# A change to a kernel

A Trainium2 kernel in raw Bass. Each change is traced through the code before it is run; then its result is given, and at the end why.

## The inputs

From the reference program:

~~~python
kernel_name = 'mk_metaformer_d1_conv_nchw768_r4_6ead0f'
~~~

The reference program's inputs, by name, type and shape:

~~~text
x: float32 [8, 192, 16, 16]
L0_conv_Wq: float32 [192, 192]
L0_conv_Wk: float32 [192, 192]
L0_conv_Wv: float32 [192, 192]
L0_conv_Wo_w: float32 [192, 192]
L0_conv_Wo_b: float32 [192]
L0_conv_rel_pos_bias: float32 [12, 225]
L0_conv_rel_coords: int32 [64, 64]
L0_ffn_Ws: float32 [192, 9]
L0_ffn_bs: float32 [9]
L0_ffn_W1: float32 [9, 192, 768]
L0_ffn_b1: float32 [9, 768]
L0_ffn_W2: float32 [9, 768, 192]
L0_ffn_b2: float32 [9, 192]
~~~

## The kernel

This version passes the check below. Parts that the changes do not touch are left out, as marked.

~~~python
from contextlib import ExitStack
import concourse.bass as bass
from concourse import mybir
F32 = mybir.dt.float32
F16 = mybir.dt.float16
I32 = mybir.dt.int32
U32 = mybir.dt.uint32
ALU = mybir.AluOpType
ACT = mybir.ActivationFunctionType
AX = mybir.AxisListType.X
B, C, IMG = 8, 192, 16
WS, NH = 8, 12
HD = C // NH
L = WS * WS
T = 128
NT = B * IMG * IMG // T
TPI = IMG * IMG // T
CH = 96
NE, FF = 9, 768
NF = FF // 128
# ... lines 21 to 32 stand in the diff
S_SCALE = 1.0 / float(HD) ** 0.5
LC = C - 128
TAIL = 128 - LC
HW = C + LC
XW = HW + C + TAIL
ONE = HW + C
# ... lines 39 to 43 left out
def packed_transposes(pe, bank, rows, ident16):
    for block in range(4):
        mm = pe.transpose(bank[:, block, :], rows[:, block * 128:(block + 1) * 128], ident16[:, :])
# ... lines 47 to 51 left out
def build(nc, x, Wq, Wk, Wv, Wo_w, Wo_b, rpb, rel, Ws, bs, W1, b1, W2, b2, out):
# ... lines 53 to 55 left out
    bias_by_head = nc.dram_tensor("bias_by_head", (NH, L, L), F32, kind="Internal").ap()
    with ExitStack() as whole:
# ... lines 58 to 70 left out
        x2 = sbw("x2", [128, NT, C], F32)
# ... lines 72 to 82 left out
        row = sbw("row", [128, NT], U32)
# ... lines 84 to 86 left out
def attention(nc, g):
    (ident, ident16, ones16, w1s, w2s,  x2, xhl, xhT, lg, tri, ltm, eio, kio, jio, xs) = (
        g[n] for n in ("ident", "ident16", "ones16", "w1s", "w2s", "x2", "xhl", "xhT",
                       "lg", "tri", "ltm", "eio", "kio", "jio", "xs"))
    b2s, pid, w1stage, w2stage = (g[n] for n in ("b2s", "pid", "w1stage", "w2stage"))
    x, Wo_b, rpb, rel, Ws, bs, W1, b1, W2, b2 = (
        g[n] for n in ("x", "Wo_b", "rpb", "rel", "Ws", "bs", "W1", "b1", "W2", "b2"))
# ... lines 94 to 98 left out
    SB = 3
    HP = 32
    LG = L // 4
    with ExitStack() as ctx:
        def sb(name, shape, dt):
            return ctx.enter_context(nc.sbuf_tensor(name, shape, dt))
        def pb(name, cols, dt=F32):
            return ctx.enter_context(nc.psum_tensor(name, [128, cols], dt))
        def sem(name):
            return ctx.enter_context(nc.semaphore(name))
        xin = sb("xin", [CH, XI, 2, IMG * IMG], F32)
        xn = sb("xn", [128, C], F32)
# ... lines 111 to 117 stand in the diff
        on = sb("on", [128, C], F32)
        oT = sb("oT", [CH + 1, 2, T], F32)
        xhf = sb("xhf", [128, C], F32)
        bias = sb("bias", [128, NH * L], F32)
# ... lines 122 to 133 stand in the diff
        rden = sb("rden", [128, NH], F32)
        zeros = xhT[:, NT - 2:, :, :].rearrange("p t b n -> p (t b n)")[:, 0:FF]
        HL = L // 2
        idx = [xhl[:, :, :].rearrange("p t c -> p (t c)")[:, 0:2 * HL * L].bitcast(I32),
            x2[:, :, :].rearrange("p t c -> p (t c)")[:, NT * C - HL * L:NT * C].bitcast(I32)]
        room = xhT[:, :, :, :].rearrange("p t b n -> p (t b n)").bitcast(F32)
        tab = room[0:NH, 0:2 * TH]
# ... lines 141 to 148 left out
        hot = w2flat[0:TH, HOT_E * per_e:HOT_E * per_e + 2 * L * L].rearrange("p (k l m) -> p k l m", k=2, l=L)
        away = sc[:, :, :].rearrange("p s c -> p (s c)").bitcast(F16)[:, 0:2 * HL * L].rearrange(
            "p (i c) -> p i c", i=2)
        bias_rows = pT[:, :, :, :].rearrange("p s n q -> p (s n q)")[:, 0:2 * 8 * L].rearrange(
# ... lines 153 to 157 left out
        p_qk = pb("p_qk", 512)
        p_v = pb("p_v", 512)
        p_s = pb("p_s", 1024)
# ... lines 161 to 166 left out
        tab_loaded = sem("tab_loaded")
# ... lines 168 to 170 left out
        consts0 = sem("consts0")
# ... lines 172 to 175 left out
        wt_kept = sem("wt_kept")
# ... lines 177 to 180 left out
        bias_kept = sem("bias_kept")
# ... lines 182 to 199 left out
        rstd1 = sem("rstd1")
        xn_ready = sem("xn_ready")
        xnT_mm = sem("xnT_mm")
# ... lines 203 to 209 left out
        s_biased = sem("s_biased")
# ... lines 211 to 225 left out
        rstd2 = sem("rstd2")
        xh_ready = sem("xh_ready")
        xh_hi = sem("xh_hi")
        xh_lo = sem("xh_lo")
# ... lines 230 to 233 left out
        PE_PROGRAM = (("x_to_tokens", 0), ("project_values", 1), ("weights_to_keys_1", 4),
                      ("output_projection", 5), ("xh_to_channels", 7), ("project", 1), ("scores", 2),
                      ("attend", 4), ("logits", 7), ("normed_to_channels", 0),
                      ("weights_to_keys_0", 3), ("attended_to_channels", 4))
        ACT_PROGRAM = (("keep_x", 0), ("keep_attendedT", 5), ("keep_values_0", 1), ("split", 0),
# ... lines 239 to 245 stand in the diff
        STEPS = NT + 1 + max(lag for program in (PE_PROGRAM, ACT_PROGRAM, DVE_PROGRAM, POOL_PROGRAM)
                             for _, lag in program)
        QUARTERS = 4 * (NE - 1)
        FIRST_SPLIT = 2
        STEPS = max(STEPS, FIRST_SPLIT + QUARTERS // 2)
        BIAS_BANKS = (p_s[:, 0:512], p_s[:, 512:1024])
# ... lines 252 to 258 stand in the diff
            for name, lag in program:
                if name == "split":
                    if 0 <= quarter < QUARTERS:
                        split(quarter // 4, (0, 2, 1, 3)[quarter % 4])
                        quarter += 1
                elif 0 <= step - lag < NT:
                    by_name[name](step - lag)
# ... lines 266 to 272 left out
        def _(sp):
# ... lines 274 to 282 left out
            def bias_to_queries():
                sp.wait_ge(bias_kept, 2)
                for j in range(4):
                    sp.dma_start(bias_by_head[:, j * LG:(j + 1) * LG, :].rearrange("h l m -> h (l m)"),
                                 bias_rows[HP * j:HP * j + NH, :, :].rearrange("h b c -> h (b c)")
                                 ).then_inc(bias_stored, 16)
                sp.wait_ge(bias_stored, 16 * 4)
                for w in range(2):
                    sp.dma_start(bias[w * L:(w + 1) * L, :].rearrange("l (h m) -> l h m", h=NH),
                                 bias_by_head.rearrange("h l m -> l h m")).then_inc(bias_ready, 16)
            image(0)
            for m in range(4):
                sp.dma_start(watt[:, m, :, :],
# ... lines 296 to 304 stand in the diff
                sp.dma_start(wsr[place:place + 1, BIAS, :], bs.unsqueeze(0)).then_inc(small_loaded, 16)
            sp.dma_start(b1stage, b1).then_inc(small_loaded, 16)
            for half in range(2):
                sp.dma_start(b2stage[half * ER:half * ER + NE, :], b2).then_inc(small_loaded, 16)
            image(1)
            sp.wait_ge(consts0, 7)
            sp.dma_start(w1s[LC:128, :, BIAS, :], zeros[LC:128, :].unsqueeze(1).to_broadcast([128 - LC, NE, FF])
# ... lines 312 to 341 left out
        def _(pool):
            pool.memset(ident[:, :], 0.0).then_inc(consts0, 1)
            pool.memset(ident16[:, :], 0.0).then_inc(consts0, 1)
            pool.memset(tri[:, :], 1.0).then_inc(consts0, 1)
            pool.memset(mask8[:, :], 1.0).then_inc(consts0, 1)
            pool.memset(ltm[:, :, :], 1.0).then_inc(consts0, 1)
            pool.memset(zeros, 0.0).then_inc(consts0, 1)
            pool.memset(minus_half[:, :], -0.5).then_inc(consts0, 1)
            pool.wait_ge(consts0, 7)
            for m in (ident, ident16):
                pool.affine_select(out=m[:, :], in_=m[:, :], compare_op=ALU.not_equal, fill=1.0, base=0,
                                   pattern=[[-1, 128]], channel_multiplier=1).then_inc(consts0, 1)
            pool.affine_select(out=tri[:, :], in_=tri[:, :], compare_op=ALU.is_gt, fill=0.0, base=0,
                               pattern=[[1, 128]], channel_multiplier=-1).then_inc(consts0, 1)
# ... lines 356 to 367 stand in the diff
                      allow_small_or_imprecise_dtypes=True).then_inc(consts0, 1)
            pool.iota(kio[:, :], [[T, NT]], base=0, channel_multiplier=0,
                      allow_small_or_imprecise_dtypes=True).then_inc(consts0, 1)
            pool.iota(jio[:, :], [[1, NR]], base=0, channel_multiplier=0,
                      allow_small_or_imprecise_dtypes=True).then_inc(consts0, 1)
# ... lines 373 to 399 stand in the diff
                                   ).then_inc(xh_lo, 1)
            def split_low(e, k):
                if k < 2:
                    pool.wait_ge(w1_scaled, 2 * e + k + 1)
                    c = slice(k * FF // 2, (k + 1) * FF // 2)
                    pool.tensor_tensor(w1s[:, e, LO, c], w1stage[:, HI, c], w1s[:, e, HI, c], ALU.subtract
                                       ).then_inc(w1_lo, 1)
            for step in range(STEPS):
                if step == 4:
                    pool.dma_start(xs[0:NR * T, :].rearrange("(j p) c -> p j c", p=T),
                                   zeros[:, 0:XW].unsqueeze(1).to_broadcast([128, NR, XW])).then_inc(xs_zeroed, 16)
                stages(step, POOL_PROGRAM, (rstd_1, softmax_shift, rstd_2, xh_low), split_low)
        @block.scalar
        def _(act):
            for i in range(2):
                act.dma_start(idx[i], rel.rearrange("l m -> (l m)")[i * HL * L:(i + 1) * HL * L].unsqueeze(0)
                              .to_broadcast([128, HL * L])).then_inc(idx_loaded[i], 16)
            def keep_weights():
                for m, bank in enumerate((p_qk, p_v, p_t[0], p_t[1])):
# ... lines 419 to 426 stand in the diff
            def keep_table():
                act.wait_ge(tab_mm, 1)
                act.activation(tab16[:, :, 0, 0:NH], p_s[0:TH, 0:2 * NH].rearrange("p (k h) -> p k h", k=2), ACT.Copy
                               ).then_inc(small_hi, 1)
            def small_weights():
                act.wait_ge(small_loaded, 16 * 10)
                act.activation(ws16[:, HI:BIAS + 1, :], wsr[:, :, :], ACT.Copy, scale=SF).then_inc(small_hi, 1)
                act.activation(b2s[:, :], b2stage[:, :], ACT.Copy, scale=SF).then_inc(small_hi, 1)
                act.activation(b1hl[:, 0, :], b1stage, ACT.Copy, scale=SF).then_inc(small_hi, 1)
            def away_from_row():
                act.wait_ge(consts, 1)
                for i in range(2):
                    act.wait_ge(idx_loaded[i], 16)
                    act.activation(away[:, i, :], idx[i], ACT.Identity, bias=minus_row[:, 0:1]
                                   ).then_inc(away_ready, 1)
            def keep_bias():
                act.wait_ge(bias_mm, 1)
                for b, bank in enumerate(BIAS_BANKS):
                    act.activation(bias_rows[:, b, :], bank, ACT.Copy).then_inc(bias_kept, 1)
            def keep_x(t):
                act.wait_ge(xT_mm, t + 1)
                act.activation(x2[:, t, :], p_x[:, 0:C], ACT.Copy).then_inc(x_kept, 1)
            def keep_normedT(t):
                act.wait_ge(xnT_mm, t + 1)
# ... lines 451 to 453 left out
                act.activation(xnT[:, t % 2, :, :], p_n[0:CH, 0:2 * T].rearrange("p (k n) -> p k n", k=2),
                               ACT.Copy).then_inc(xnT_ready, 1)
            def keep_queries(t):
# ... lines 457 to 459 left out
                act.activation(q[:, t % 2, :, :], p_qk[:, 0:2 * T].rearrange("p (c n) -> p c n", c=2), ACT.Copy
# ... lines 461 to 463 left out
            def keep_values_0(t):
# ... lines 465 to 469 left out
                act.activation(v2[0:L, t % VB, :, :, 0, 0:HD], values(0), ACT.Copy).then_inc(v_kept[0], 1)
            def exponentials(t):
                act.wait_ge(s_sub, t + 1)
                act.activation(sc[:, t % SB, :], sc[:, t % SB, :], ACT.Exp).then_inc(p_ready, 1)
            def weightsT_0(t):
# ... lines 475 to 477 left out
                act.activation(pT[:, t % 2, 0:3, :], p_t[0][:, 0:3 * T].rearrange("p (n q) -> p n q", n=3), ACT.Copy
                               ).then_inc(pT_kept[0], 1)
            def keep_attendedT(t):
# ... lines 481 to 483 left out
                act.activation(oT[0:CH, :, :], p_n[0:CH, 0:2 * T].rearrange("p (k n) -> p k n", k=2),
                               ACT.Copy).then_inc(oT_ready, 1)
            def xh_high(t):
                act.wait_ge(xh_ready, t + 1)
                act.activation(xhl[:, t, C:HW], xhf[:, 128:C], ACT.Copy)
                act.activation(xhl[:, t, 0:C], xhf[:, :], ACT.Copy).then_inc(xh_hi, 1)
            def keep_xhT(t):
# ... lines 491 to 496 left out
                act.activation(xhT[:, t, :, :], p_n[:, 0:2 * T].bitcast(F16).rearrange("p (b n) -> p b n", b=4),
                               ACT.Copy).then_inc(xhT_ready, 1)
            def split_high(e, k):
                if k < 2:
                    if k == 0:
                        act.wait_ge(w1_loaded, 16 * 3 * (e + 1))
                    c = slice(k * FF // 2, (k + 1) * FF // 2)
                    act.activation(w1s[:, e, HI:MIX + 1, c], w1stage[:, :, c], ACT.Copy, scale=SF).then_inc(w1_hi, 1)
                    act.wait_ge(w1_hi, 2 * e + k + 1)
                    act.activation(w1stage[:, HI, c], w1stage[:, HI, c], ACT.Copy, scale=SF).then_inc(w1_scaled, 1)
                else:
# ... lines 508 to 512 left out
                    r = slice((k - 2) * NF // 2, (k - 1) * NF // 2)
                    act.activation(w2s[:, e, 0, r, :], w2stage[:, r, :], ACT.Copy, scale=SF).then_inc(w2_hi, 1)
            away_from_row()
            for step in range(STEPS):
                if step == 1:
                    keep_weights()
                    keep_table()
                if step == 3:
                    small_weights()
                stages(step, ACT_PROGRAM, (keep_x, keep_normedT, keep_queries, keep_values_0, exponentials, weightsT_0,
                                           keep_attendedT, xh_high, keep_xhT), split_high)
        @block.vector
        def _(dve):
            dve.memset(tab[:, :], 0.0).then_inc(dve_consts, 1)
# ... lines 527 to 530 left out
            def more_constants():
# ... lines 532 to 534 left out
                for h in range(2):
                    for w in range(2):
                        dve.memset(v2[64 * h:64 * h + 64, :, w, :, h, HD], 1.0).then_inc(dve_consts, 1)
# ... lines 538 to 542 left out
            def table_low():
                dve.wait_ge(small_hi, 1)
                dve.tensor_tensor(tab16[:, :, 1, 0:NH], p_s[0:TH, 0:2 * NH].rearrange("p (k h) -> p k h", k=2),
                                  tab16[:, :, 0, 0:NH], ALU.subtract).then_inc(small_lo, 1)
            def small_weights():
                dve.wait_ge(small_hi, 4)
                dve.wait_ge(consts, 1)
                for lo, src, hi in (
# ... lines 551 to 555 left out
                    dve.scalar_tensor_tensor(out=lo, in0=src, scalar=SF, in1=hi, op0=ALU.mult,
                                             op1=ALU.subtract).then_inc(small_lo, 1)
                dve.tensor_scalar(pid[ER:2 * ER, :], pid[ER:2 * ER, :], float(-ER), None, ALU.add)
            def one_hots():
                for i in range(2):
                    dve.wait_ge(away_ready, i + 1)
# ... lines 562 to 576 stand in the diff
            def head_blocks(t):
                dve.wait_ge(qk_mm, t + 1)
# ... lines 579 to 586 stand in the diff
                        keys.rearrange("p (w m) -> p w m", w=2).unsqueeze(2).to_broadcast(shape),
                        mask[128 - rows:128, :].unsqueeze(1).unsqueeze(3).to_broadcast(shape), ALU.mult)
                blk.then_inc(kbd_ready, 1)
            def keep_values_1(t):
                dve.wait_ge(v_mm, t + 1)
                if t == 0:
                    dve.wait_ge(dve_consts, 11)
                if t >= VB:
                    dve.wait_ge(pv_mm, t - VB + 1)
                dve.tensor_copy(v2[L:2 * L, t % VB, :, :, 1, 0:HD], values(1)).then_inc(v_kept[1], 1)
            def add_bias(t):
                if t == 0:
                    dve.wait_ge(bias_ready, 16 * 2)
                dve.wait_ge(s_mm, t + 1)
# ... lines 601 to 608 stand in the diff
                    dve.wait_ge(s_sub, t - 1)
                dve.tensor_reduce(mx[:, t % 2, :], sc[:, t % SB, :].rearrange("p (h m) -> p h m", h=NH), AX, ALU.max
                                  ).then_inc(s_max, 1)
            def weightsT_1(t):
                dve.wait_ge(pT_mm[1], t + 1)
                if t >= 2:
# ... lines 615 to 617 left out
            def normalise(t):
                dve.wait_ge(pv_mm, t + 1)
                heads = p_v[:, 0:NH * VW].rearrange("p (h d) -> p h d", h=NH)
                if t >= 1:
                    dve.wait_ge(o_norm, t)
                dve.reciprocal(rden[:, :], heads[:, :, HD]).then_inc(rden_ready, 1)
                dve.wait_ge(rden_ready, t + 1)
                if t >= 1:
                    dve.wait_ge(oT_mm, t)
                dve.tensor_tensor(on[:, :].rearrange("p (h d) -> p h d", h=NH), heads[:, :, 0:HD],
                                  rden[:, :].unsqueeze(2).to_broadcast([128, NH, HD]), ALU.mult).then_inc(o_norm, 1)
            def residual(t):
                dve.wait_ge(wo_mm, t + 1)
# ... lines 631 to 647 stand in the diff
                    c = slice(k * FF // 2, (k + 1) * FF // 2)
                    mix = w1s[LC:128, e, MIX, c]
                    dve.scalar_tensor_tensor(out=mix, in0=w1stage[LC:128, MIX, c], scalar=SF, in1=mix, op0=ALU.mult,
                                             op1=ALU.subtract).then_inc(w1_mix_lo, 1)
                else:
                    r = slice((k - 2) * NF // 2, (k - 1) * NF // 2)
                    dve.wait_ge(w2_hi, 2 * e + k - 1)
                    dve.scalar_tensor_tensor(out=w2s[:, e, 1, r, :], in0=w2stage[:, r, :], scalar=SF,
                                             in1=w2s[:, e, 0, r, :], op0=ALU.mult, op1=ALU.subtract
                                             ).then_inc(w2_lo, 1)
            def keep_logits(t):
                dve.wait_ge(lg_mm, t + 1)
                dve.tensor_scalar(lg[:, t, :], p_x[:, 0:NE], 1.0 / SF, None, ALU.mult).then_inc(lg_kept, 1)
            one_hots()
            for step in range(STEPS):
                if step == 1:
                    table_low()
                    more_constants()
# ... lines 666 to 673 stand in the diff
            def transpose_weights():
                pe.wait_ge(watt_loaded, 16 * 4)
                for m, bank in enumerate((p_qk, p_v, p_t[0], p_t[1])):
                    for k in range(2):
                        for r in range(2):
# ... lines 679 to 685 stand in the diff
                mm.then_inc(tab_mm, 1)
            def position_bias():
                pe.wait_ge(hot_ready, 4)
                pe.wait_ge(small_lo, 1)
                pe.wait_ge(wt_kept, 4)
                for b, bank in enumerate(BIAS_BANKS):
                    for k in range(2):
                        for a in range(2):
                            for j in range(4):
                                first = j * LG + b * LG // 2
                                mm = pe.matmul(bank[HP * j:HP * (j + 1), :], tab16[:, k, a, :],
                                               hot[:, k, first:first + LG // 2, :].rearrange("p l m -> p (l m)"),
# ... lines 698 to 712 left out
            def normed_to_channels(t):
                pe.wait_ge(xn_ready, t + 1)
                bank_read("normed_to_channels", t, P_N_READ)
                for k in range(2):
                    mm = pe.transpose(to_windows(p_n[0:CH, k * T:(k + 1) * T]), xn[:, k * CH:(k + 1) * CH],
                                      ident[:, :])
                mm.then_inc(xnT_mm, 1)
            def project(t):
                pe.wait_ge(xnT_ready, t + 1)
                if t == 0:
                    pe.wait_ge(wt_kept, 4)
# ... lines 724 to 726 left out
                for c in range(3):
                    for k in range(2):
                        mm = pe.matmul(p_qk[:, c * T:(c + 1) * T], wT[:, k, c * 128:(c + 1) * 128], xnT[:, t % 2, k, :],
# ... lines 730 to 733 left out
            def project_values(t):
                pe.wait_ge(xnT_ready, t + 1)
                if t == 0:
                    pe.wait_ge(wt_kept, 4)
                bank_read("project_values", t, P_V_READ)
                by_parity = wT[:, :, 2 * C:3 * C].rearrange("p k (n h d) -> p k h n d", n=NP, h=2)
                for w in range(2):
                    for k in range(2):
                        for h in range(2):
                            mm = pe.matmul(p_v[h * L:(h + 1) * L, w * CH:(w + 1) * CH],
                                           xnT[:, t % 2, k, w * L:(w + 1) * L], by_parity[:, k, h, :, :],
                                           start=(k == 0), stop=(k == 1))
                mm.then_inc(v_mm, 1)
            def scores(t):
                pe.wait_ge(q_kept, t + 1)
                pe.wait_ge(kbd_ready, t + 1)
                if t == 0:
# ... lines 751 to 758 stand in the diff
                                       keys[row:row + RG, t % 2, w, :, :], start=True, stop=True)
                mm.then_inc(s_mm, 1)
            def weights_to_keys(t, h):
                pe.wait_ge(p_ready, t + 1)
                if t >= 1:
                    pe.wait_ge(pT_kept[h], t)
                for n in range(3):
                    pair = 3 * h + n
                    mm = pe.transpose(p_t[h][:, n * T:(n + 1) * T],
                                      sc[:, t % SB, pair * 2 * L:(pair + 1) * 2 * L], ident[:, :])
# ... lines 769 to 773 left out
            def attend(t):
# ... lines 775 to 778 left out
                for n, pair in enumerate(PAIRS):
                    for w in range(2):
                        mm = pe.matmul(p_v[w * L:(w + 1) * L, pair * 2 * VW:(pair + 1) * 2 * VW],
                                       pT[:, t % 2, n, w * L:(w + 1) * L], v2[:, t % VB, w, pair, :, :],
# ... lines 783 to 798 left out
            def xh_to_channels(t):
                pe.wait_ge(xh_lo, t + 1)
# ... lines 801 to 805 left out
            def logits(t):
# ... lines 807 to 810 left out
                for n, (w, b, rows) in enumerate(PACKED):
                    mm = pe.matmul(p_x[:, 0:NE], xhT[0:rows, t, b, :], ws16[0:rows, w, :], start=(n == 0),
# ... lines 813 to 818 left out
            for step in range(STEPS):
                if step == 1:
                    transpose_weights()
                stages(step, PE_PROGRAM, (x_to_tokens, normed_to_channels, project, project_values, scores,
                                          weights_to_keys_0, weights_to_keys_1, attend, attended_to_channels,
                                          output_projection, xh_to_channels, logits), None)
def experts(nc, g):
    (ident, ident16, ones16, w1s, w2s,  x2, xhl, xhT, lg, tri, ltm, eio, kio, jio, pmax, omp, slot, etile, xs,
     ys, out) = (
        g[n] for n in ("ident", "ident16", "ones16", "w1s", "w2s", "x2", "xhl", "xhT",
                       "lg", "tri", "ltm", "eio", "kio", "jio", "pmax", "omp", "slot", "etile", "xs", "ys", "out"))
    b2s, pid, w1stage, w2stage, row = (g[n] for n in ("b2s", "pid", "w1stage", "w2stage", "row"))
# ... lines 831 to 836 left out
    MIX_STEP = FIRST + NR + 3
# ... lines 838 to 843 left out
    def mixes(step):
        first = 3 * (step - MIX_STEP)
        if step < MIX_STEP or step > N:
            return range(0)
        return range(min(first, NT), NT if step == N else min(first + 3, NT))
    with ExitStack() as ctx:
        def sb(name, shape, dt):
            return ctx.enter_context(nc.sbuf_tensor(name, shape, dt))
# ... lines 852 to 910 left out
        def _(pool):
            e = NE - 1
            def last_expert(half):
                c = slice(half * FF // 2, (half + 1) * FF // 2)
                r = slice(half * NF // 2, (half + 1) * NF // 2)
                pool.wait_ge(last_hi, 2 * half + 2)
                pool.tensor_tensor(w1s[:, e, LO, c], w1stage[:, HI, c], w1s[:, e, HI, c], ALU.subtract
                                   ).then_inc(last_lo, 1)
                pool.tensor_tensor(w2s[:, e, 1, r, :], w2stage[:, r, :], w2s[:, e, 0, r, :], ALU.subtract
# ... lines 920 to 924 left out
                pool.tensor_tensor(mix, w1stage[LC:128, MIX, c], mix, ALU.subtract).then_inc(last_lo, 1)
# ... lines 926 to 936 left out
            for t in range(NT):
                if t >= GB:
                    pool.wait_ge(mixed, t - GB + 1)
                pool.indirect_dma_start(out=sel[:, t % GB, :], out_offset=None, in_=ys,
                                        in_offset=bass.IndirectOffsetOnAxis(ap=row[:, t:t + 1], axis=0)
# ... lines 942 to 963 left out
        def _(act):
# ... lines 965 to 975 left out
            def tokens(j):
# ... lines 977 to 979 left out
                act.activation(tokT[:, j % 2, :, :], p_k[:, 0:2 * T].bitcast(F16).rearrange("p (b n) -> p b n", b=4),
                               ACT.Copy).then_inc(tokT_ready, 1)
            def keep_result(t):
# ... lines 983 to 986 left out
                act.activation(outc[:, b % 2, :, (t % TPI) * T:(t % TPI + 1) * T],
                               p_f[t % 2][0:CH, 0:2 * T].rearrange("p (k n) -> p k n", k=2), ACT.Copy
                               ).then_inc(fin_kept, 1)
            def last_expert(half):
                e = NE - 1
                c = slice(half * FF // 2, (half + 1) * FF // 2)
                act.activation(w1stage[:, :, c], w1stage[:, :, c], ACT.Copy, scale=SF).then_inc(last_scaled, 1)
                act.wait_ge(last_scaled, 2 * half + 1)
                act.activation(w1s[0:LC, e, BIAS, c], w1stage[0:LC, MIX, c], ACT.Copy)
                act.activation(w1s[:, e, HI:MIX + 1, c], w1stage[:, :, c], ACT.Copy).then_inc(last_hi, 1)
                r = slice(half * NF // 2, (half + 1) * NF // 2)
                act.activation(w2stage[:, r, :], w2stage[:, r, :], ACT.Copy, scale=SF).then_inc(last_scaled, 1)
                act.wait_ge(last_scaled, 2 * half + 2)
                act.activation(w2s[:, e, 0, r, :], w2stage[:, r, :], ACT.Copy).then_inc(last_hi, 1)
            act.wait_ge(ex_in, 1)
            act.activation(ex[:, :, :], ex[:, :, :], ACT.Exp).then_inc(ex_out, 1)
            for n in range(N + 2):
                j = next_routed(n)
                if j is not None:
# ... lines 1006 to 1015 left out
        def _(dve):
            dve.tensor_scalar(ohc[:, :], pid[:, 0:1].to_broadcast([128, T]), 0.0, None, ALU.is_equal
# ... lines 1018 to 1023 left out
            def by_expert(column):
                return column.unsqueeze(2).to_broadcast([128, NT, NE])
            def over_tiles(row):
                return row.unsqueeze(1).to_broadcast([128, NT, NE])
            top, total, expert, slotf = (r16[:, i, :] for i in range(4))
            def choose_experts():
                link(dve.tensor_reduce(top, lg[:, :, :], AX, ALU.max))
                link(dve.tensor_tensor(lg[:, :, :], lg[:, :, :], by_expert(top), ALU.subtract))
                dve.tensor_copy(ex[:, :, :], lg[:, :, :]).then_inc(ex_in, 1)
                link(dve.tensor_scalar(cand[:, :, :], lg[:, :, :], 0.0, float(NE), ALU.is_lt, ALU.mult))
                link(dve.tensor_tensor(cand[:, :, :], cand[:, :, :], over_tiles(eio[:, :]), ALU.add))
# ... lines 1035 to 1037 left out
            def probabilities():
                dve.wait_ge(ex_out, 1)
                link(dve.tensor_reduce(total, ex[:, :, :], AX, ALU.add))
                link(dve.reciprocal(total, total))
                link(dve.scalar_tensor_tensor(out=pmax[:, :], in0=expert, scalar=0.0, in1=total, op0=ALU.is_gt,
                                              op1=ALU.mult))
                link(dve.tensor_scalar(omp[:, :], pmax[:, :], -1.0 / SF, 1.0 / SF, ALU.mult, ALU.add))
            count, tiles, first, end = (cnt[:, i, :] for i in range(4))
            def slots():
# ... lines 1047 to 1049 left out
                link(dve.tensor_tensor(above, count.unsqueeze(2).to_broadcast([128, NE, NT]),
                                       kio[:, :].unsqueeze(1).to_broadcast([128, NE, NT]), ALU.is_gt))
                link(dve.tensor_reduce(tiles, above, AX, ALU.add))
                before = big[:, 0:NE * NE].rearrange("p (e k) -> p e k", e=NE)
                link(dve.tensor_tensor(before, tiles.unsqueeze(1).to_broadcast([128, NE, NE]), ltm[:, :, :], ALU.mult))
                link(dve.tensor_reduce(first, before, AX, ALU.add))
                link(dve.tensor_tensor(end, first, tiles, ALU.add))
                link(dve.memset(first[:, 0:1], float(NR)))
                link(dve.tensor_scalar(first, first, float(T), None, ALU.mult))
                link(dve.tensor_tensor(cand[:, :, :], p_k[:, 0:NT * NE].rearrange("p (t e) -> p t e", e=NE),
                                       over_tiles(first), ALU.add))
                link(dve.tensor_tensor(cand[:, :, :], cand[:, :, :], oh[:, :, :], ALU.mult))
                link(dve.tensor_reduce(slotf, cand[:, :, :], AX, ALU.add))
                dve.tensor_copy(slot[:, :], slotf).then_inc(slots_ready, 1)
                dve.tensor_scalar(row[:, :], slotf, float(NR * T - 1), None, ALU.min).then_inc(rows_ready, 1)
            def tile_experts():
                chosen = [128, NR, NE - 1]
                passed = big[:, 0:NR * (NE - 1)].rearrange("p (j e) -> p j e", e=NE - 1)
                link(dve.tensor_tensor(passed, end[:, 1:NE].unsqueeze(1).to_broadcast(chosen),
                                       jio[:, :].unsqueeze(2).to_broadcast(chosen), ALU.is_le))
                link(dve.tensor_reduce(ejf[:, 0, :], passed, AX, ALU.add))
                link(dve.tensor_scalar(ejf[:, 1, :], ejf[:, 0, :], 1.0, float(NE - 1), ALU.add, ALU.min))
# ... lines 1072 to 1085 left out
            def hidden_lo(n):
                for h in range(2):
# ... lines 1088 to 1090 left out
                    dve.tensor_tensor(hp[:, n % 2, 1, HF * h:HF * h + HF, :],
                                      hf[:, n % 2, h, :].rearrange("p (f t) -> p f t", f=HF),
                                      hp[:, n % 2, 0, HF * h:HF * h + HF, :], ALU.subtract).then_inc(h_lo[h], 1)
            def keep_y(n):
                kind, i = TILES[n]
                dve.wait_ge(y_mm, n + 1)
                if kind == "common":
                    dve.scalar_tensor_tensor(out=x2[:, i, :], in0=p_y[n % 2][:, 0:C], scalar=omp[:, i:i + 1],
                                             in1=x2[:, i, :], op0=ALU.mult, op1=ALU.add).then_inc(y_kept, 1)
                else:
                    if i >= YB:
                        dve.wait_ge(y_stored[i % YB], 16 * (i // YB))
                    dve.tensor_scalar(yo[:, i % YB, :], p_y[n % 2][:, 0:C], 1.0 / SF, None, ALU.mult
                                      ).then_inc(y_kept, 1)
            def mix(t):
# ... lines 1106 to 1109 left out
                dve.scalar_tensor_tensor(out=fin[:, t % FB, :], in0=sel[:, t % GB, :], scalar=pmax[:, t:t + 1],
                                         in1=x2[:, t, :], op0=ALU.mult, op1=ALU.add).then_inc(mixed, 1)
            choose_experts()
            probabilities()
            for n in range(N + 1):
                j = next_routed(n)
                if j is not None:
# ... lines 1117 to 1125 left out
                if j is not None:
# ... lines 1127 to 1234 left out
~~~

## The check

Each version is built for the chip and then run in the instruction-level simulator with its race detector on. The run must end, and the outputs must be finite and agree with the reference within bounds. A version can fail by a data race, a semaphore race, a deadlock, NaN or inf, wrong values, a read of memory that it has not written, or a refusal by the build. The simulator fills memory that was never written with NaN and refuses most reads of bytes that still belong to an earlier tile.

## Change 1, to the kernel above

~~~diff
--- before.py
+++ after.py
@@ -21,12 +21,13 @@
 NR = (NT * T + (NE - 1) * (T - 1)) // T
 TBL = (2 * WS - 1) ** 2
 TH = (TBL + 1) // 2
-HG = 4
+HG = 2
 RG = HG * HD
 GW = HG * L
-HEAD_GROUPS = (0, 2, 1)
 NP = NH // 2
-PAIRS = [g * HG // 2 + n for g in HEAD_GROUPS for n in range(HG // 2)]
+PAIRS = (0, 1, 4, 2, 3, 5)
+BW = NP // 2 * GW
+KT = C - 128
 VW = HD + 1
 PASSES = ((0, 0), (0, 1), (1, 0))
 SF = 64.0
@@ -111,7 +112,7 @@
         xnT = sb("xnT", [CH, 2, 2, T], F32)
         q = sb("q", [128, 2, 2, T], F32)
         ka = sb("ka", [128, 2, 2, HG, L], F32)
-        kc = sb("kc", [RG, 2, 2, HG, L], F32)
+        kc = sb("kc", [KT, 2, 2, HG, L], F32)
         v2 = sb("v2", [128, VB, 2, NP, 2, VW], F32)
         sc = sb("sc", [128, SB, NH * L], F32)
         pT = sb("pT", [128, 2, NP, T], F32)
@@ -122,12 +123,14 @@
         wT = sb("wT", [CH, 2, 3 * C], F32)
         woT = sb("woT", [CH + 1, 2, C], F32)
         ws16 = sb("ws16", [128, 4, NE], F16)
-        mask8 = sb("mask8", [128, 2 * HG], F32)
+        mask8 = sb("mask8", [128, 4 * HG], F32)
+        mask4 = sb("mask4", [128, 2 * HG], F32)
         mask = sb("mask", [128, HG], F32)
         tab16 = sb("tab16", [TH, 2, 2, HP], F16)
         minus_row = sb("minus_row", [128, 1], F32)
         stat = sb("stat", [128, 2, 2, 6], F32)
         mv = sb("mv", [128, 2, 2, 2], F32)
+        minus_mean = sb("minus_mean", [128, 2, 2], F32)
         rstd = sb("rstd", [128, 2, 2], F32)
         minus_half = sb("minus_half", [128, 1], F32)
         mx = sb("mx", [128, 2, NH], F32)
@@ -239,7 +242,7 @@
                        ("keep_queries", 1), ("keep_xhT", 7), ("exponentials", 3), ("xh_high", 6), ("split", 0),
                        ("keep_normedT", 0), ("weightsT_0", 3))
         DVE_PROGRAM = (("statistics_1", 0), ("keep_values_1", 1), ("weightsT_1", 4),
-                       ("residual", 5), ("split", 0), ("xh", 6), ("normed", 0), ("head_blocks", 1), ("add_bias", 2),
+                       ("residual", 5), ("split", 0), ("head_blocks", 1), ("add_bias", 2),
                        ("normalise", 4), ("keep_logits", 7), ("row_max", 2), ("split", 0))
         POOL_PROGRAM = (("rstd_1", 0), ("softmax_shift", 3), ("split", 0), ("rstd_2", 5), ("xh_low", 6),
                         ("split", 0))
@@ -252,7 +255,8 @@
         def values(h):
             return p_v[h * L:(h + 1) * L, 0:C].rearrange("p (w n d) -> p w n d", w=2, n=NP)
         def score_cols(place):
-            return slice(place * GW, (place + 1) * GW)
+            first = place // 3 * 512 + place % 3 * GW
+            return slice(first, first + GW)
         def stages(step, program, functions, split):
             by_name = {f.__name__: f for f in functions}
             quarter = 2 * (step - FIRST_SPLIT)
@@ -296,9 +300,8 @@
                              mats[m].rearrange("(r o) c -> o r c", r=2)).then_inc(watt_loaded, 16)
             sp.dma_start(woT[CH:CH + 1, 0, :], Wo_b.unsqueeze(0)).then_inc(small_loaded, 16)
             sp.wait_ge(dve_consts, 3)
-            for place, g in enumerate(HEAD_GROUPS):
-                sp.dma_start(tab[place * HG:(place + 1) * HG, 0:TBL], rpb[g * HG:(g + 1) * HG, :]
-                             ).then_inc(tab_loaded, 16)
+            for place, first, heads in ((0, 0, 4), (4, 8, 2), (6, 4, 4), (10, 10, 2)):
+                sp.dma_start(tab[place:place + heads, 0:TBL], rpb[first:first + heads, :]).then_inc(tab_loaded, 16)
             packed(wsr, Ws, small_loaded)
             sp.dma_start(wsr[0:LC, BIAS, :], Ws[128:C]).then_inc(small_loaded, 16)
             for place in (LC, LC + 1):
@@ -356,12 +359,14 @@
             pool.affine_select(out=ltm[:, :, :], in_=ltm[:, :, :], compare_op=ALU.is_gt, fill=0.0, base=0,
                                pattern=[[1, NE], [-1, NE]], channel_multiplier=0).then_inc(consts0, 1)
             pool.affine_select(out=mask8[:, :], in_=mask8[:, :], compare_op=ALU.is_ge, fill=0.0, base=0,
-                               pattern=[[-HD, 2 * HG]], channel_multiplier=1).then_inc(consts0, 1)
+                               pattern=[[-HD, 4 * HG]], channel_multiplier=1).then_inc(consts0, 1)
             pool.wait_ge(consts0, 12)
             pool.affine_select(out=mask8[:, :], in_=mask8[:, :], compare_op=ALU.is_ge, fill=0.0, base=HD - 1,
-                               pattern=[[HD, 2 * HG]], channel_multiplier=-1).then_inc(consts0, 1)
+                               pattern=[[HD, 4 * HG]], channel_multiplier=-1).then_inc(consts0, 1)
             pool.wait_ge(consts0, 13)
-            pool.tensor_tensor(mask[:, :], mask8[:, 0:HG], mask8[:, HG:2 * HG], ALU.add).then_inc(consts0, 1)
+            pool.tensor_tensor(mask4[:, :], mask8[:, 0:2 * HG], mask8[:, 2 * HG:4 * HG], ALU.add).then_inc(consts0, 1)
+            pool.wait_ge(consts0, 14)
+            pool.tensor_tensor(mask[:, :], mask4[:, 0:HG], mask4[:, HG:2 * HG], ALU.add).then_inc(consts0, 1)
             pool.iota(minus_row[:, :], [[0, 1]], base=0, channel_multiplier=-1,
                       allow_small_or_imprecise_dtypes=True).then_inc(consts0, 1)
             pool.iota(eio[:, :], [[1, NE]], base=0, channel_multiplier=0,
@@ -373,27 +378,37 @@
             pool.iota(pid[:, :], [[0, 1]], base=0, channel_multiplier=1,
                       allow_small_or_imprecise_dtypes=True).then_inc(consts0, 1)
             pool.memset(ltm[:, :, 0:1], 0.0).then_inc(consts0, 1)
-            pool.wait_ge(consts0, 19)
+            pool.wait_ge(consts0, 20)
             pool.memset(ones16[:, :], 1.0).then_inc(consts, 1)
             def softmax_shift(t):
                 pool.wait_ge(s_max, t + 1)
                 s = sc[:, t % SB, :].rearrange("p (h m) -> p h m", h=NH)
                 pool.tensor_tensor(s, s, mx[:, t % 2, :].unsqueeze(2).to_broadcast([128, NH, L]),
                                    ALU.subtract).then_inc(s_sub, 1)
+            def normed(out, t, ln):
+                return pool.tensor_scalar(out[:, :], x2[:, t, :], minus_mean[:, ln, t % 2:t % 2 + 1],
+                                          rstd[:, ln, t % 2:t % 2 + 1], ALU.add, ALU.mult)
             def inverse_deviation(t, ln, eps, ready, shifted, done):
                 r = rstd[:, ln, t % 2:t % 2 + 1]
                 pool.wait_ge(ready, t + 1)
                 pool.tensor_scalar(r, mv[:, ln, t % 2, 1:2], eps, None, ALU.add).then_inc(shifted, 1)
-                pool.wait_ge(shifted, t + 1)
+                pool.tensor_scalar(minus_mean[:, ln, t % 2:t % 2 + 1], mv[:, ln, t % 2, 0:1], -1.0, None, ALU.mult
+                                   ).then_inc(shifted, 1)
+                pool.wait_ge(shifted, 2 * t + 2)
                 pool.tensor_tensor(r, r, minus_half[:, :], ALU.pow).then_inc(done, 1)
             def rstd_1(t):
-                if t >= 2:
-                    pool.wait_ge(xn_ready, t - 1)
                 inverse_deviation(t, 0, 1e-6, mv1, rstd1a, rstd1)
+                pool.wait_ge(rstd1, t + 1)
+                if t >= 1:
+                    pool.wait_ge(xnT_mm, t)
+                normed(xn, t, 0).then_inc(xn_ready, 1)
             def rstd_2(t):
-                if t >= 2:
-                    pool.wait_ge(xh_ready, t - 1)
                 inverse_deviation(t, 1, 1e-5, mv2, rstd2a, rstd2)
+                pool.wait_ge(rstd2, t + 1)
+                if t >= 1:
+                    pool.wait_ge(xh_hi, t)
+                    pool.wait_ge(xh_lo, t)
+                normed(xhf, t, 1).then_inc(xh_ready, 1)
             def xh_low(t):
                 pool.wait_ge(xh_hi, t + 1)
                 pool.tensor_tensor(xhl[:, t, HW:HW + C], xhf[:, :], xhl[:, t, 0:C], ALU.subtract
@@ -419,8 +434,8 @@
                     act.wait_ge(wt_mm, m + 1)
                     by_half = bank[0:CH, 0:2 * C].rearrange("p (k o) -> p k o", k=2)
                     if m == 1:
-                        act.activation(wT[:, :, C:C + RG], by_half[:, :, 128:C], ACT.Copy)
-                        act.activation(wT[:, :, C + RG:2 * C], by_half[:, :, 0:128], ACT.Copy).then_inc(wt_kept, 1)
+                        act.activation(wT[:, :, C:C + KT], by_half[:, :, 128:C], ACT.Copy)
+                        act.activation(wT[:, :, C + KT:2 * C], by_half[:, :, 0:128], ACT.Copy).then_inc(wt_kept, 1)
                     else:
                         act.activation(wT[:, :, m * C:(m + 1) * C] if m < 3 else woT[0:CH, :, :], by_half, ACT.Copy
                                        ).then_inc(wt_kept, 1)
@@ -562,15 +577,10 @@
                     for k in range(2):
                         dve.tensor_scalar(hot[:, k, i * HL:(i + 1) * HL, :].rearrange("p l m -> p (l m)"),
                                           away[0:TH, i, :], float(k * TH), None, ALU.is_equal).then_inc(hot_ready, 1)
-            def normed(t):
-                dve.wait_ge(rstd1, t + 1)
-                if t >= 1:
-                    dve.wait_ge(xnT_mm, t)
-                dve.scalar_tensor_tensor(out=xn[:, :], in0=x2[:, t, :], scalar=mv[:, 0, t % 2, 0:1],
-                                         in1=rstd[:, 0, t % 2:t % 2 + 1].to_broadcast([128, C]),
-                                         op0=ALU.subtract, op1=ALU.mult).then_inc(xn_ready, 1)
             def statistics_1(t):
                 dve.wait_ge(x_kept, t + 1)
+                if t >= 2:
+                    dve.wait_ge(xn_ready, t - 1)
                 dve.bn_stats(stat[:, 0, t % 2, :], x2[:, t, :]).then_inc(stat1, 1)
                 dve.wait_ge(stat1, t + 1)
                 dve.bn_aggr(mv[:, 0, t % 2, :], stat[:, 0, t % 2, :]).then_inc(mv1, 1)
@@ -579,8 +589,8 @@
                 dve.wait_ge(q_kept, t + 1)
                 if t >= 2:
                     dve.wait_ge(s_mm, t - 1)
-                for dst, keys in ((ka, p_qk[:, 2 * T:3 * T]), (kc, p_qk[RG:2 * RG, T:2 * T])):
-                    rows = 128 if dst is ka else RG
+                for dst, keys in ((ka, p_qk[:, 2 * T:3 * T]), (kc, p_qk[KT:2 * KT, T:2 * T])):
+                    rows = 128 if dst is ka else KT
                     shape = [rows, 2, HG, L]
                     blk = dve.tensor_tensor(
                         dst[:, t % 2, :, :, :],
@@ -601,8 +611,10 @@
                 if t >= SB:
                     dve.wait_ge(pT_mm[0], t - SB + 1)
                     dve.wait_ge(pT_mm[1], t - SB + 1)
-                dve.scalar_tensor_tensor(out=sc[:, t % SB, :], in0=p_s[:, 0:NH * L], scalar=S_SCALE,
-                                         in1=bias[:, :], op0=ALU.mult, op1=ALU.add).then_inc(s_biased, 1)
+                dve.scalar_tensor_tensor(out=sc[:, t % SB, :].rearrange("p (b c) -> p b c", b=2),
+                                         in0=p_s[:, :].rearrange("p (b c) -> p b c", b=2)[:, :, 0:BW], scalar=S_SCALE,
+                                         in1=bias[:, :].rearrange("p (b c) -> p b c", b=2), op0=ALU.mult, op1=ALU.add
+                                         ).then_inc(s_biased, 1)
             def row_max(t):
                 dve.wait_ge(s_biased, t + 1)
                 if t >= 2:
@@ -631,17 +643,11 @@
                 dve.scalar_tensor_tensor(out=x2[:, t, :], in0=p_x[:, 0:C], scalar=1.0, in1=x2[:, t, :],
                                          op0=ALU.mult, op1=ALU.add).then_inc(x2_ready, 1)
                 dve.wait_ge(x2_ready, t + 1)
+                if t >= 2:
+                    dve.wait_ge(xh_ready, t - 1)
                 dve.bn_stats(stat[:, 1, t % 2, :], x2[:, t, :]).then_inc(stat2, 1)
                 dve.wait_ge(stat2, t + 1)
                 dve.bn_aggr(mv[:, 1, t % 2, :], stat[:, 1, t % 2, :]).then_inc(mv2, 1)
-            def xh(t):
-                dve.wait_ge(rstd2, t + 1)
-                if t >= 1:
-                    dve.wait_ge(xh_hi, t)
-                    dve.wait_ge(xh_lo, t)
-                dve.scalar_tensor_tensor(out=xhf[:, :], in0=x2[:, t, :], scalar=mv[:, 1, t % 2, 0:1],
-                                         in1=rstd[:, 1, t % 2:t % 2 + 1].to_broadcast([128, C]),
-                                         op0=ALU.subtract, op1=ALU.mult).then_inc(xh_ready, 1)
             def split_low(e, k):
                 if k < 2:
                     dve.wait_ge(w1_hi, 2 * e + k + 1)
@@ -666,8 +672,8 @@
                     tails()
                 if step == 3:
                     small_weights()
-                stages(step, DVE_PROGRAM, (statistics_1, normed, head_blocks, keep_values_1, add_bias, row_max,
-                                           weightsT_1, normalise, residual, xh, keep_logits), split_low)
+                stages(step, DVE_PROGRAM, (statistics_1, head_blocks, keep_values_1, add_bias, row_max,
+                                           weightsT_1, normalise, residual, keep_logits), split_low)
         @block.tensor
         def _(pe):
             pe.wait_ge(consts, 1)
@@ -679,7 +685,7 @@
                             mm = pe.transpose(bank[0:CH, k * C + r * CH:k * C + (r + 1) * CH],
                                               watt[:, m, r, k * CH:(k + 1) * CH], ident[0:CH, 0:CH])
                     mm.then_inc(wt_mm, 1)
-                pe.wait_ge(tab_loaded, 16 * 3)
+                pe.wait_ge(tab_loaded, 16 * 4)
                 for k in range(2):
                     mm = pe.transpose(p_s[0:TH, k * NH:(k + 1) * NH], tab[:, k * TH:(k + 1) * TH],
                                       ident[0:NH, 0:NH])
@@ -751,8 +757,9 @@
                     pe.wait_ge(bias_kept, 2)
                 else:
                     pe.wait_ge(s_biased, t)
-                for g, chunk, row, place in ((0, 0, 0, 0), (1, 0, RG, 2), (2, 1, 0, 1)):
-                    keys = kc if g == 2 else ka
+                for place in (0, 3, 1, 4, 2, 5):
+                    chunk, row = divmod(PAIRS[place] * RG, 128)
+                    keys = (ka, kc)[chunk]
                     for w in range(2):
                         mm = pe.matmul(p_s[w * L:(w + 1) * L, score_cols(place)],
                                        q[row:row + RG, t % 2, chunk, w * L:(w + 1) * L],
~~~

### Trace

1. Hunks in the diff's order.
- Constants: `HG` 4→2, so `RG`=32 and `GW`=128. `PAIRS`=(0,1,4,2,3,5), `BW`=6//2·128=384, `KT`=64.
- `kc` takes `KT` rows. `mask8` is [128,8], `mask4` [128,4], `mask` [128,2]; `minus_mean` [128,2,2] is new.
- `DVE_PROGRAM` loses `xh` (lag 6) and `normed` (lag 0). `POOL_PROGRAM` is unaltered context.
- `score_cols` gives 512·(place//3)+128·(place%3) in `p_s`.
- The `tab` loads become four DMAs; the PE wait becomes `16 * 4`.
- Pool mask building gains one add; the final `consts0` wait becomes 20.
- Pool gains `normed`, called by `rstd_1` and `rstd_2`, with new waits on `xnT_mm`, `xh_hi`, `xh_lo`.
- `wT` slicing uses `KT`; `head_blocks` uses `KT`; `add_bias` reads two banks.
- `statistics_1` waits on `xn_ready`; `residual` waits on `xh_ready`.
- `scores` loops over six places, with K=32.

2. Are the head order and key layout consistent? Places 0..5 hold pairs 0,1,4,2,3,5, that is heads 0-1, 2-3, 8-9, 4-5, 6-7, 10-11. The loads `((0, 0, 4), (4, 8, 2), (6, 4, 4), (10, 10, 2))` put heads 0-3 at rows 0-3, 8-9 at 4-5, 4-7 at 6-9 and 10-11 at 10-11. These agree. Four loads of 16 meet `pe.wait_ge(tab_loaded, 16 * 4)`.
`divmod(PAIRS[place] * RG, 128)` gives (0,0), (0,32), (1,0), (0,64), (0,96), (1,32). Chunk 1 of `q` has queries 128-191 in rows 0-63. `wT[:, :, C:C + KT]` puts keys 128-191 in rows 64-127 of the same chunk, which `p_qk[KT:2 * KT, T:2 * T]` reads. `kc` rows 0-63 cover rows 0..31 and 32..63. The layout closes.

3. Is the mask right? `mask8` column j is one on partitions 16j..16j+15, for j=0..7. `mask4` repeats it modulo 64, and `mask` modulo 32, so `mask[p, j]` is one where (p//16)%2=j. For `kc`, `mask[64:128]` has the same phase. `pool.wait_ge(consts0, 14)` stands between the two dependent adds. Increments: 7 memsets, 5 selects, 1 select, 2 adds, 5 iotas except that `pid` is among them, and the `ltm` memset: 7+5+1+2+5=20, then one more makes 21 against the wait of 20.

4. Correction to that count: the selects after the first wait are `ident`, `ident16`, `tri`, `ltm`, `mask8`, five, giving 12, which matches `wait_ge(consts0, 12)`. The second `mask8` select gives 13, the adds 14 and 15. The iotas are `minus_row`, `eio`, `kio`, `jio`, `pid`, giving 20, and the `ltm` memset gives 21. The former total by the same count was 20 against a wait of 19. The extra add shifts both by one, so the wait never asks for more than arrives. Whether a wait one short of the total could be a semaphore race: the last memset only touches `ltm`, whose reader is in `experts`; the printed passing constant 19 has the same slack, and the added instruction does not enlarge it.

5. Do the scores stay in their banks? Places 0-2 fill columns 0-383 and places 3-5 fill 512-895. `add_bias` reads `[:, :, 0:BW]` of two 512-column halves, shape [128,2,384], and `sc` and `bias` split as 2×384. Every read byte is written by the six places over both `w`. Only one input is in PSUM. This closes.

6. Which row tiles write one bank? Before, bank 0 took row 0 twice and bank 1 took row 64 once. Now bank 0 takes rows 0, 32, 0 and bank 1 rows 64, 96, 32, on the same output quadrants. The Trainium skill's PSUM page says that two TensorE writes from different row tiles of one tiling mode into one bank × quadrant collide. The loop order 0,3,1,4,2,5 puts four matmuls' starts between place 0 with `w=0` and place 1 with `w=0`, counting from the first. No wait separates them. The skill's TensorE page has row-tiled matmuls overlapping, so this stays open as a possible bank conflict; it depends on overlap in time.

7. `rstd_1` on Pool. `shifted` rises by 2 per tile, and the wait `2 * t + 2` needs all of them. `rstd` and `minus_mean` slot t%2 were last read by `normed` of t-2; `statistics_1(t)` waits `xn_ready >= t-1` before `mv1` rises, and Pool waits for `mv1`, so reuse is ordered. For t=1, `xnT_mm >= 1` needs `normed_to_channels(0)` at PE step 0, whose `xn_ready` came from Pool step 0. No cycle shows there.
`residual(t)` rewrites `x2[:, t, :]` only after `wo_mm`, which descends from `xnT_mm`, hence from Pool's read. This closes.

8. `rstd_2` on Pool. The lags are `("rstd_2", 5), ("xh_low", 6)` and `stages` runs `for name, lag in program` in that order.
- Step 5: `rstd_2(0)`; no `xh_lo` wait, `xh_ready` becomes 1. `xh_low` has index -1 and is skipped.
- Step 6: `rstd_1(6)`, `softmax_shift(3)`, a split, then `rstd_2(1)`. It waits `mv2 >= 2`, `shifted >= 4`, `rstd2 >= 2`, then `pool.wait_ge(xh_hi, t)` with t=1, then `pool.wait_ge(xh_lo, t)` with t=1.
Who raises `xh_lo` to 1? The printed increment is `).then_inc(xh_lo, 1)` in `xh_low`. `xh_low(0)` is issued at step 0+6=6, after `rstd_2(1)` in the same Pool stream.

9. Could that wait be met otherwise? `xh_hi` can reach 1, since Act's `xh_high(0)` at step 6 only needs `xh_ready >= 1`. But `xh_low(0)` sits behind the wait on the same Pool queue, and the wait holds that stream. Pool therefore waits for its own later instruction. Formerly `xh(t)` ran on DVE at step t+6, while `xh_low(t-1)` ran on Pool at step t+5, so the other engine supplied it. The move brought the lag to 5 and onto the same queue. With t running to 15, the wait is needed from t=1 on every schedule.
The consequence spreads: PE's `xh_to_channels(0)` at step 7 waits `xh_lo >= 1`, and DVE later waits for Pool's `s_max` consumer and `xn_ready`.

10. Other places, briefly. `residual` waits `xh_ready >= t-1`; for t=2 that is 1, from step 5, so it closes. `normed` on Pool takes only SBUF operands, with two pointer scalars of F32; legal for GpSimd, as `x2`, `minus_mean` and `rstd` are all SBUF tensors. `minus_mean` is written before `shifted` reaches 2t+2, so no unwritten read.

11. Weighing. The self-wait of Pool at step 6, `pool.wait_ge(xh_lo, t)` ahead of `xh_low(t-1)`, is certain on every schedule. The row-tile conflict of step 6 arises earlier, in `scores(0)`, but only as a possibility that rests on overlap. The forecast is a hang, with a PSUM conflict as the second possibility.

Verdict before the run: it deadlocks (chance of passing: 3 in 100).

### Result

The version failed with a data race.

~~~text
PsumBankConflict: PSUM bank conflict (core 0): PE WRITE(p_s) and the earlier PE WRITE(p_s) both use PSUM bank 4, partitions 0-31, and nothing orders them: the earlier instruction is PE instruction #89 and engine PE is only synchronized with PE instructions through #72. PSUM collision: two Tensor Engine matmuls from different row tiles (stationary operands at SBUF partitions 0 and 32, tiling mode 32x64) write the same PSUM bank quadrant (partitions 0-63 and 0-63) without ordering. The PE array runs different row tiles of one tiling mode concurrently; on trn2 this is NRT error 1004 (PSUM_COLLISION) at 4 or more fp32 columns per matmul and silently wrong sums at 1-2 columns.
Prior Instruction I-1900 :  PE Matmult wait:S[bias_kept]>=2 out=[dt.float32@p_s_set:[[1024, 64], [1, 128]]] in=[dt.float32@ka_set:[[512, 32], [1, 128]], dt.float32@q_set:[[512, 32], [1, 64]]] start_tensor_calc=True stop_tensor_calc=True tile_size=(32, 64) tile_position=(0, 0) 
Current Instruction I-1904 :  PE Matmult out=[dt.float32@p_s_set+128:[[1024, 64], [1, 128]]] in=[dt.float32@ka_set+16384:[[512, 32], [1, 128]], dt.float32@q_set+16384:[[512, 32], [1, 64]]] start_tensor_calc=True stop_tensor_calc=True tile_size=(32, 64) tile_position=(32, 0) 
~~~

## Trying a fix

Step 6 found this: I-1900 at row tile 0 and I-1904 at row tile 32 write bank 4, partitions 0-63. Each bank takes three row-tile turns, so in this patch semaphore waits separate three two-bank groups. Steps 8 and 9's hidden Pool self-wait needs `xh_low` before `rstd_2`.

~~~diff
--- before.py
+++ after.py
@@ -212,4 +212,5 @@
         s_mm = sem("s_mm")
         s_biased = sem("s_biased")
+        s_group = sem("s_group")
         s_max = sem("s_max")
         s_sub = sem("s_sub")
@@ -245,5 +246,5 @@
                        ("residual", 5), ("split", 0), ("head_blocks", 1), ("add_bias", 2),
                        ("normalise", 4), ("keep_logits", 7), ("row_max", 2), ("split", 0))
-        POOL_PROGRAM = (("rstd_1", 0), ("softmax_shift", 3), ("split", 0), ("rstd_2", 5), ("xh_low", 6),
+        POOL_PROGRAM = (("rstd_1", 0), ("softmax_shift", 3), ("split", 0), ("xh_low", 6), ("rstd_2", 5),
                         ("split", 0))
         STEPS = NT + 1 + max(lag for program in (PE_PROGRAM, ACT_PROGRAM, DVE_PROGRAM, POOL_PROGRAM)
@@ -758,5 +759,8 @@
                 else:
                     pe.wait_ge(s_biased, t)
-                for place in (0, 3, 1, 4, 2, 5):
+                for n, place in enumerate((0, 3, 1, 4, 2, 5)):
+                    if n in (2, 4):
+                        mm.then_inc(s_group, 1)
+                        pe.wait_ge(s_group, 2 * t + n // 2)
                     chunk, row = divmod(PAIRS[place] * RG, 128)
                     keys = (ka, kc)[chunk]
~~~

Places 0 and 3, 1 and 4, 2 and 5 use different banks, and `s_group` reaches exactly 2t+1 and 2t+2 before the later groups. `xh_low(t-1)` now precedes `rstd_2(t)`, and Act's `xh_high(t-1)` needs only the previous Pool step. The risks are a cycle through left-out bank waits and a shortage of semaphores; both look small. Chance of passing: 86 in 100.

The patched version passed the check.

The run confirms that the two patched orders together pass the check; the patched version was not run on a chip. The `s_group` waits cure the row-tile fault but give up overlap between groups. With these places two waits or explicit drains are needed, because bank 5 takes rows 64, 96 and 32; the groups need not each hold a place of both banks, since bank 4 alone, in the order 0, 2, 1, needs one. "needs only the previous Pool step" is false: `("exponentials", 3)` precedes `xh_high` and needs that step's `softmax_shift`.

## Why change 1 failed

The deciding rule is printed in the message and on the Trainium skill's PSUM page: different row tiles of one tiling mode must not write one bank × quadrant unsynchronised. Queue order does not help, because row tiles overlap. Before the change, within `scores`, row 0 alone wrote the first bank and row 64 alone the second.

A chip could meet the fault too: the PSUM page measured error 1004 at 4 or more columns, and these matmuls have 128. This kernel was not run there.

The trace in hindsight. Step 6 listed the rows per bank correctly and noted "No wait separates them". It then left the matter open because "it depends on overlap in time", and step 11 ranked it below the hang as "only as a possibility". Yet the check fails two accesses that nothing orders, whether or not they overlap in a run, and step 11 itself saw that `scores(0)` comes first. `("scores", 2)` places it at step 2, against step 6 for Pool's self-wait.

Steps 8 and 9 hold by the code: with `("rstd_2", 5), ("xh_low", 6)`, `rstd_2(1)` waits for `xh_lo` ahead of `xh_low(0)` on the same queue. The failing run never reached it. The patched version lists `("xh_low", 6), ("rstd_2", 5)`, and so does not have it. Step 9's "Pool's `s_max` consumer" is `softmax_shift`, which raises the `s_sub` that DVE's `row_max` waits on.

To carry over. When a change splits a matmul's contraction into smaller row tiles, list the start row of every matmul per PSUM bank × quadrant, and treat two different rows of one tiling mode without a wait or an explicit drain between them as a certain failure of a check that asks for ordering. Among several faults, rank a conflict that the run reaches before a hang stops it above the hang.
